# A change to a kernel

A Trainium2 kernel in raw Bass. Each change is traced through the code before it is run; then its result is given, and at the end why.

## The inputs

From the reference program:

~~~python
kernel_name = 'mk_xattn_ffn_d2_seqx_r8_d1ad93'
~~~

The reference program's inputs, by name, type and shape:

~~~text
x: float32 [4, 256, 256]
ctx_1024: float32 [4, 256, 128]
mask_BxS2_bf1: bool [4, 256]
L0_xattn_in_proj_w: float32 [256, 128]
L0_xattn_conv_w: float32 [256, 4]
L0_xattn_conv_b: float32 [256]
L0_xattn_x_proj_w: float32 [40, 256]
L0_xattn_dt_proj_w: float32 [256, 8]
L0_xattn_dt_proj_b: float32 [256]
L0_xattn_A_log: float32 [256, 16]
L0_xattn_D: float32 [256]
L0_ffn_gate_w: float32 [32, 256]
L0_ffn_w_gate_proj: float32 [32, 96, 256]
L0_ffn_w_up_proj: float32 [32, 96, 256]
L0_ffn_w_down_proj: float32 [32, 256, 96]
L1_xattn_Wq: float32 [256, 2048]
L1_xattn_Wk: float32 [128, 1024]
L1_xattn_Wv: float32 [128, 1024]
L1_xattn_Wo: float32 [2048, 256]
L1_ffn_centroids: float32 [16, 256]
L1_ffn_gate_bias: float32 [16]
L1_ffn_wg_s: float32 [256, 256]
L1_ffn_wu_s: float32 [256, 256]
L1_ffn_wd_s: float32 [256, 256]
L1_ffn_wg: float32 [16, 256, 128]
L1_ffn_wu: float32 [16, 256, 128]
L1_ffn_wd: float32 [16, 128, 256]
~~~

## The kernel

This version passes the check below. Parts that the changes do not touch are left out, as marked.

~~~python
from contextlib import ExitStack
import concourse.bass as bass
from concourse import mybir
F32 = mybir.dt.float32
F32R = mybir.dt.float32r
U8 = mybir.dt.uint8
ALU = mybir.AluOpType
ACT = mybir.ActivationFunctionType
AX_X = mybir.AxisListType.X
P = 128
BATCHES, SEQ, WIDTH = 4, 256, 256
TOKENS = BATCHES * SEQ
CHUNKS = TOKENS // P
HALVES = 2
HT = TOKENS // HALVES
HC = CHUNKS // HALVES
HB = BATCHES // HALVES
WH = WIDTH // P
# ... lines 19 to 22 left out
E1, I1, TOP1 = 16, 128, 2
# ... lines 24 to 28 left out
HEADS, KV_HEADS, HD = 16, 8, 128
GROUP = HEADS // KV_HEADS
# ... lines 31 to 47 left out
BLOCKS = HT * TOP1 // P + E1 - 1
PAIRS = (BLOCKS + 1) // 2
ROUNDS = HALVES * PAIRS
# ... lines 51 to 59 left out
        self.engine, self.sem, self.passed = engine, sem, {}
    def wait_ge(self, name, count):
        if count > self.passed.get(name, 0):
            self.engine.wait_ge(self.sem(name), count)
            self.passed[name] = count
# ... lines 65 to 76 left out
def build(nc, x, ctx_t, key_mask, in_proj_t, ssm_small, x_proj_t, dt_proj_t, gate_t, centroids_t, gate_bias,
          ffn0_w, attn_proj_w, attn_out_w, ffn1_w, out):
    stack = ExitStack()
    with stack:
        sem = Signals(nc, stack)
        top, region_of = [(nc.sbuf_base + 63) // 64 * 64], {}
        def place(name, shape, dtype=F32):
            size = 1
            for n in shape[1:]:
                size *= n
            size *= 1 if dtype == U8 else 4
            t = nc.alloc_sbuf_tensor_at(name, shape, dtype, offset=top[0])
            region_of[name] = top[0]
            top[0] += (size + 31) // 32 * 32
            return t
# ... lines 92 to 94 left out
        x_tok = place("x_tok", [P, CHUNKS, WIDTH])
# ... lines 96 to 114 left out
        x_norm = place("x_norm", [P, HC, WIDTH])
# ... lines 116 to 119 left out
        logits = place("logits", [P, HC, E0])
# ... lines 121 to 124 left out
        route_t = place("route_t", [E0, HT])
# ... lines 126 to 131 left out
        top[0] = region_of["hidden0_hi"]
        fold_raw = [place(f"fold_raw{i}", [P, PIECE + WO_PIECE]) for i in range(2)]
        assert top[0] <= region_of["route_bc0"]
        top[0] = region_of["route_bc0"]
        fold_t = [place(f"fold_t{i}", [P, PIECE]) for i in range(2)]
        assert top[0] <= end
        top[0] = region_of["w2_hi"]
        fold_sb = [place(f"fold_sb{i}", [P, 2 * WO_PIECE]) for i in range(2)]
        assert top[0] <= region_of["gated0"]
        top[0] = region_of["gated0"]
# ... lines 142 to 144 left out
        top[0] = region_of["hidden2_lo"]
# ... lines 146 to 155 left out
        top[0] = end
# ... lines 157 to 169 left out
        for i, parts in enumerate((("u_sb", "delta"), ("delta_u", "z_gate"))):
            pair = []
# ... lines 172 to 176 left out
        top[0] = shared_region
        ctx_hi = place("ctx_hi", [P, TOKENS], F32R)
        ctx_lo = place("ctx_lo", [P, TOKENS], F32R)
        mask_bias = place("mask_bias", [P, BATCHES, SEQ])
# ... lines 181 to 188 left out
        attention_end = top[0]
        top[0] = region_of["gated0"]
        q_split = [split_pair(f"q_t{i}", [P, HT]) for i in range(4)]
        assert top[0] <= shared_region
        top[0] = (nc.sbuf_usable_end - 4 * E1 * PIECE) // 32 * 32
        assert top[0] >= attention_end
        experts = place("experts", [P, E1 * 3, WIDTH])
        experts_end = top[0]
        top[0] = region_of["xt_whole"]
# ... lines 198 to 203 left out
        weight_of = [place(f"weight_of{h}", [P, TOP1, HC]) for h in range(HALVES)]
        ends = place("ends", [P, TOP1 + 1, HC])
        slot_of_token = [place(f"slot_of_token{h}", [P, TOP1, HC], I32) for h in range(HALVES)]
        blocks_of = place("blocks_of", [P, E1])
        base_of = place("base_of", [P, E1])
        numbers = place("numbers", [P, BLOCKS])
        compared = place("compared", [P, 8, E1])
# ... lines 211 to 225 stand in the diff
        bank = [banks[:, i, :] for i in range(8)]
        decay_bank = [banks[:, 2 + EH * i:2 + EH * (i + 1), :] for i in range(2)]
        bc_dram = nc.dram_tensor("bc_scratch", (2 * DS, TOKENS), F32).ap()
        fold_dram = nc.dram_tensor("fold_scratch", (KV_HEADS, P, 2 * WO_PIECE), F32).ap()
        route_dram = [nc.dram_tensor(f"route_scratch{h}", (E0, HT), F32).ap() for h in range(HALVES)]
        slots_dram = [nc.dram_tensor(f"slots_scratch{h}", (BLOCKS * P, WIDTH), F32).ap() for h in range(HALVES)]
# ... lines 232 to 241 left out
        GROUPS, HEAD_UNITS = len(groups), len(heads)
        units0 = [(c, h) for h in range(HALVES) for c in range(FFN0_CHUNKS)]
        units1 = [(c, h) for h in range(HALVES) for c in range(SHARED_CHUNKS)]
        U0, U1 = len(units0), len(units1)
        units = [(0, c, h) for c, h in units0] + [(1, c, h) for c, h in units1]
        routed = [layer == 0 for layer, c, _ in units]
# ... lines 248 to 292 left out
        def half_and_pair(r):
            return divmod(r, PAIRS)
        def blocks_in(r):
            return min(2, BLOCKS - 2 * (r % PAIRS))
        def rows_of(dram, r):
# ... lines 298 to 304 stand in the diff
            return min(u for u, (n, _, h) in enumerate(units) if (n, h) == (layer, half))
        def ffn0_segments(c):
# ... lines 307 to 321 left out
        def half_of(k):
            return k % 2
# ... lines 324 to 351 left out
        def _(e):
            at = Waits(e, sem)
            held, misc_taken = {}, [0]
            def take(b, freed):
                if b in held:
                    at.wait_ge(*held[b])
                held[b] = freed
                return bank[b]
            def misc(key, freed, ring=(0, 1)):
                b = bank_of[key] = ring[misc_taken[0] % 2]
                misc_taken[0] += 1
                return take(b, freed)
# ... lines 364 to 420 left out
                last.then_inc(sem("acc_turn"), 1)
            def turn_x(k, w, ring=(0, 1)):
                at.wait_ge("x_norm", k - 1)
                ps = misc(("xt", k, w), ("xt_lo", 2 * (k - 2) + w + 1), ring)
                for j in range(HC):
                    last = e.transpose(ps[:, j * P:(j + 1) * P], x_norm[:, j, w * P:(w + 1) * P], identity[:, :])
                last.then_inc(sem("x_turn"), 1)
            def route_logits_whole():
                at.wait_ge("xt_whole", WH)
                at.wait_ge("ld_late", 64)
                ps = misc(("logits", 0), ("route_t", 1), (2, 3))
# ... lines 432 to 443 stand in the diff
                last.then_inc(sem("logits"), 1)
            def turn_logits(k, ring=(0, 1)):
                r = router_of(k)
                n = E0 if r < 2 else E1
                at.wait_ge("route_t", r + 1)
                freed = ("logits_kept", r + 1) if r < 2 else ("affinity", r - 1)
                ps = misc(("logits_t", r), freed, ring)
                for j in range(HC):
                    last = e.transpose(ps[:, j * n:(j + 1) * n], route_t[0:n, j * P:(j + 1) * P], identity[0:n, 0:n])
                last.then_inc(sem("logits_turn"), 1)
            def turn_route(k, ring=(0, 1)):
                r = router_of(k)
                n = E0 if r < 2 else E1
                at.wait_ge("route_w", r + 1)
                ps = misc(("route", r), ("route_rows", r + 1), ring)
                for j in range(HC):
                    last = e.transpose(ps[0:n, j * P:(j + 1) * P], route_w[:, j, 0:n], identity[:, :])
                last.then_inc(sem("route_turn"), 1)
            def gate_up_whole(u):
                w = w_whole[u % WHOLE_SLOTS]
                at.wait_ge(f"ld_whole{u % WHOLE_SLOTS}", 16 * (u // WHOLE_SLOTS + 1))
                at.wait_ge("xt_whole", WH)
# ... lines 466 to 472 left out
            def down_whole(u):
# ... lines 474 to 481 left out
                last.then_inc(sem("down"), 1)
            def gate_up(u):
# ... lines 484 to 498 left out
            def down(u):
# ... lines 500 to 508 left out
                for w in range(WH):
                    b = acc_banks(k)[w]
                    ps = take(b, (f"acc_copy{w}", k - 3)) if first else bank[b]
                    cut = slice(2 * WIDTH + w * P, 2 * WIDTH + (w + 1) * P)
                    last = product3(e, ps[:, :], hi[:, cut], lo[:, cut], s_hi[:, :], s_lo[:, :], first, final)
                last.then_inc(sem("down"), 1)
            def spread_route(u):
                at.wait_ge("route_rows", 1)
                at.wait_ge("consts", 7)
# ... lines 518 to 528 stand in the diff
                    e.matmul(ps[:, j * E1:HC * E1], every[:, :], flat[:, 0:(HC - j) * E1], start=False, stop=False)
                for j in range(HC):
                    last = e.matmul(ps[:, HC * E1:(HC + 1) * E1], every[:, :], sel[:, j, :], start=False,
                                    stop=j == HC - 1)
                last.then_inc(sem("places"), 1)
            def transition(k, step, ring=(0, 1)):
# ... lines 535 to 550 stand in the diff
                at.wait_ge(f"ld_fold{g % 2}", 32 * (g // 2 + 1))
                for k, (b, n) in enumerate(zip(fold_banks(2 * g), (4, 2))):
                    ps = take(b, ("fold_t", 2 * g + k + 1))
# ... lines 554 to 629 left out
            def project(g, q):
                if g >= GROUPS:
                    return
                half, kv = groups[g]
                at.wait_ge("w_lo", nth_split(proj_piece[g]))
                hi, lo = w_split[split_slot[proj_piece[g]]]
                at.wait_ge("xt_lo", xt_turned(4 + half))
                ps = misc(("q", g, q), ("q_lo", GROUP * g + q + 1))
                for w in range(WH):
                    cut = slice((q * WH + w) * CTX, (q * WH + w + 1) * CTX)
                    last = product3(e, ps[:, :], hi[:, cut], lo[:, cut], xt_hi[half][:, w, :],
                                    xt_lo[half][:, w, :], w == 0, w == WH - 1)
                last.then_inc(sem("q"), 1)
            def scores(i):
# ... lines 644 to 654 left out
                last.then_inc(sem("scores"), 1)
            def turn_probs(i):
                at.wait_ge("normed", i + 1)
                ps = take(6, ("probs_t_lo", i + 1))
                for s in range(2):
                    for r in range(2):
                        last = e.transpose(ps[:, s * SEQ + r * P:s * SEQ + (r + 1) * P],
                                           probs[i % 3][:, r, s * P:(s + 1) * P], identity[:, :])
                last.then_inc(sem("probs_turn"), 1)
            def head_output(i):
                half, kv, q, b = heads[i]
                g, j = i // (GROUP * HB), i // HB
                at.wait_ge("ctx_tok_lo", HALVES)
                at.wait_ge("probs_t_lo", i + 1)
                p_hi, p_lo = probs_t[i % 2]
                ps = take(7, ("head_lo", j + 1)) if b == 0 else bank[7]
                for s in range(2):
                    t = (half * HB + b) * (SEQ // P) + s
                    last = product3(e, ps[:, b * SEQ:(b + 1) * SEQ], ctx_tok_hi[:, t, :], ctx_tok_lo[:, t, :],
                                    p_hi[:, s, :], p_lo[:, s, :], s == 0, s == 1)
                last.then_inc(sem("head"), 1)
            def project_out(i):
# ... lines 677 to 684 left out
                first, final = (kv, q) == (0, 0), (kv, q) == (KV_HEADS - 1, GROUP - 1)
                for w in range(WH):
                    ps = take(2 + w, (f"acc_copy{w}", 6 + half - 3)) if first else bank[2 + w]
# ... lines 688 to 712 stand in the diff
                    return
                h, pair = half_and_pair(r)
                at.wait_ge("expert_of", h + 1)
                for j in range(blocks_in(r)):
                    expert[r, j] = e.value_load(expert_of[h][0:1, 2 * pair + j:2 * pair + j + 1],
                                                min_val=0, max_val=E1 - 1)
            def turn_slots(r):
                if r >= ROUNDS:
# ... lines 721 to 727 stand in the diff
                                           slots_in[r % 3][:, j, w * P:(w + 1) * P], identity[:, :])
                last.then_inc(sem("slots_turn"), 1)
            def gate_up_slots(r):
                at.wait_ge("ld_experts", 16 * E1)
                at.wait_ge("slots_t", r + 1)
                ps = take(4 + r % 2, ("slots_hid", r + 1))
                for j in range(blocks_in(r)):
                    for w in range(WH):
                        last = e.matmul(ps[:, j * WIDTH:(j + 1) * WIDTH].rearrange("p (k i) -> p k i", k=2),
                                        slots_t[r % 2][:, w, j * P:(j + 1) * P],
                                        experts[:, bass.ds(expert[r, j] * 3, 2), w * P:(w + 1) * P],
                                        start=w == 0, stop=w == WH - 1)
                last.then_inc(sem("slots_gate_up"), 1)
            def turn_hid(r):
                if not 0 <= r < ROUNDS:
                    return
                at.wait_ge("slots_hid", r + 1)
# ... lines 745 to 747 left out
                last.then_inc(sem("hid_turn"), 1)
            def down_slots(r):
                if not 0 <= r < ROUNDS:
                    return
                at.wait_ge("hid_t", r + 1)
                ps = take(2 + r % 2, ("slots_out", r + 1))
                for j in range(blocks_in(r)):
                    last = e.matmul(ps[:, j * WIDTH:(j + 1) * WIDTH], hid_t[r % 2][:, j * P:(j + 1) * P],
# ... lines 756 to 788 stand in the diff
            transition(9, 2, (4, 5))
        @block.scalar
        def _(e):
            at = Waits(e, sem)
            def copy(out, source, name):
                e.activation(out, source, ACT.Copy).then_inc(sem(name), 1)
# ... lines 795 to 898 left out
                last.then_inc(sem("x_norm"), 1)
# ... lines 900 to 913 left out
            def activate_gate(u):
                at.wait_ge("gate", u + 1)
                if u >= 2:
                    at.wait_ge("mul", muls[u - 2])
                    at.wait_ge("hid", u - 1)
                e.activation(gated[u % 2][:, :], bank[4 + 2 * (u % 2)][:, :], ACT.Silu).then_inc(sem("silu"), 1)
            def round_hidden(u):
                if whole(u):
                    return
                at.wait_ge("hid", u + 1)
                at.wait_ge("down", u - 2)
                copy(hidden_split[u % 3][0][:, :], bank[5 + 2 * (u % 2)][:, :], "hid_hi")
# ... lines 926 to 1016 left out
            def round_projected(g, q):
                if g < GROUPS:
                    j = GROUP * g + q
                    at.wait_ge("q", j + 1)
                    at.wait_ge("scores", HB * (j - 3))
# ... lines 1022 to 1026 left out
            def round_head(i):
                if heads[i][3] == HB - 1:
# ... lines 1029 to 1031 left out
                    copy(head_out[j % 2][0][:, :], bank[7][:, :], "head_hi")
            def soften(i):
                at.wait_ge("masked", 2 * i + 2)
                at.wait_ge("probs_turn", i - 2)
                for r in range(2):
# ... lines 1037 to 1042 stand in the diff
            for i in range(HEAD_UNITS + 4):
                if 0 <= i - 2 < HEAD_UNITS:
                    round_probs(i - 2)
                if i < HEAD_UNITS:
# ... lines 1047 to 1049 left out
                if i < HEAD_UNITS and i % HB == 0:
                    round_projected(i // (GROUP * HB) + 1, i // HB % GROUP)
                if i in split_in_attention:
                    round_weights(split_in_attention[i])
                if 3 <= i <= 8:
# ... lines 1055 to 1095 stand in the diff
            at = Waits(e, sem)
            own = Chain(at, "vector_chain")
# ... lines 1098 to 1117 left out
            def find_variance(h):
                own.settle()
                for j in range(HC):
                    own.step(e.bn_aggr(mean_var[h][:, j, :], stats[h][:, j, :]))
                own.settle()
                e.tensor_scalar(rstd[h][:, :], mean_var[h][:, :, 1], LN_EPS, None, ALU.add).then_inc(sem("var"), 1)
            def normalise_x(k):
# ... lines 1125 to 1128 left out
                if k == 7:
                    at.wait_ge("scattered0", 16 * TOP1 * HC)
# ... lines 1131 to 1133 left out
                last.then_inc(sem("x_norm"), 1)
            def find_x_shift(k):
                h = half_of(k)
                at.wait_ge("rstd", k + 1)
                at.wait_ge("x_norm", k - 2)
                e.scalar_tensor_tensor(out=x_shift[:, :], in0=mean_var[h][:, :, 0], scalar=-1.0, in1=rstd[h][:, :],
                                       op0=ALU.mult, op1=ALU.mult).then_inc(sem("shift"), 1)
            def find_z_shift(h):
                at.wait_ge("rstd", h + 1)
                e.scalar_tensor_tensor(out=z_shift[:, h * HC:(h + 1) * HC], in0=mean_var[h][:, :, 0], scalar=-1.0,
                                       in1=rstd[h][:, :], op0=ALU.mult, op1=ALU.mult).then_inc(sem("shift"), 1)
# ... lines 1145 to 1270 left out
            def count_blocks(k):
# ... lines 1272 to 1285 left out
                e.scalar_tensor_tensor(out=place_of[:, :, :], in0=base_of[:, :].unsqueeze(1).broadcast_to([P, HC, E1]),
                                       scalar=float(P), in1=ps[:, 0:HC * E1].rearrange("p (j n) -> p j n", j=HC),
                                       op0=ALU.mult, op1=ALU.add).then_inc(sem("base"), 1)
                at.wait_ge("base", r - 1)
# ... lines 1290 to 1292 left out
            def find_slots(k):
# ... lines 1294 to 1299 left out
                e.tensor_scalar(slot_of_token[h][:, :, :], ends[:, 0:TOP1, :], -1.0, None,
                                ALU.add).then_inc(sem("slot_of"), 1)
            def find_expert_of(k):
# ... lines 1303 to 1312 left out
                e.tensor_scalar(expert_of[h][:, :], begun[:, :], -1.0, None, ALU.add).then_inc(sem("expert_of"), 1)
            def find_weights(k):
                h = half_of(k)
                own.settle()
                at.wait_ge("route_w", router_of(k) + 1)
                for m in range(TOP1):
                    own.step(e.tensor_tensor(chosen[:, :, :], place_of[:, :, :],
                                             ends[:, m, :].unsqueeze(2).broadcast_to([P, HC, E1]), ALU.is_equal))
                    own.settle()
                    own.step(e.tensor_tensor(chosen[:, :, :], chosen[:, :, :], route_w[:, :, 0:E1], ALU.mult))
                    own.settle()
                    own.step(e.tensor_reduce(weight_of[h][:, m, :], chosen[:, :, :], AX_X, ALU.add))
                    own.settle()
            def move_route(k):
# ... lines 1327 to 1329 left out
                e.tensor_copy(route_t[0:n, :], bank[bank_of["route", r]][0:n, :]).then_inc(sem("route_rows"), 1)
            def copy_acc(k):
                at.wait_ge(*finished(k))
                at.wait_ge("acc_turn", 2 * (k - 4))
# ... lines 1334 to 1339 stand in the diff
                        chunk_stats(half_of(k), 2 * pair + l)
            def transition(k, step):
# ... lines 1342 to 1358 left out
                if step == 12:
                    count_blocks(k)
# ... lines 1361 to 1367 stand in the diff
                g, h = gated[u % 2][:, :], bank[5 + 2 * (u % 2)][:, :]
                if whole(u):
                    e.tensor_tensor(h, g, h, ALU.mult).then_inc(sem("mul"), 1)
# ... lines 1371 to 1375 left out
                    at.wait_ge("down", u - 2)
                    e.tensor_tensor(hidden_whole[u % 3][:, :], h, route_bc[route_slot[u]][:, :],
                                    ALU.mult).then_inc(sem("hid"), 1)
                elif routed[u]:
                    e.tensor_tensor(h, g, h, ALU.mult).then_inc(sem("mul"), 1)
                    at.wait_ge("mul", muls[u])
                    at.wait_ge(f"ld_route{route_slot[u]}", route_landed[u])
                    e.tensor_tensor(h, h, route_bc[route_slot[u]][:, :], ALU.mult).then_inc(sem("hid"), 1)
                else:
                    e.scalar_tensor_tensor(out=h, in0=g, scalar=SHARED_RATIO, in1=h, op0=ALU.mult,
                                           op1=ALU.mult).then_inc(sem("hid"), 1)
            def rest_hidden(u):
                if whole(u):
                    return
                hi, lo = hidden_split[u % 3]
                at.wait_ge("hid_hi", nth_pair(u))
                split_rest(lo[:, :], bank[5 + 2 * (u % 2)][:, :], hi[:, :], "hid_lo")
# ... lines 1393 to 1401 left out
            e.tensor_scalar(decay[:, :, :], decay[:, :, :], -1.0, None, ALU.mult).then_inc(sem("decay_neg"), 1)
            at.wait_ge("conv", 2 * HALVES)
# ... lines 1404 to 1438 left out
            for u in range(U0):
# ... lines 1440 to 1446 left out
                if u == U0 - 8:
                    at.wait_ge("ld_late", 64)
                    e.tensor_scalar(mask_bias[:, :, :], mask_u8[:, :, :], 1.0, -MASKED, ALU.subtract,
                                    ALU.mult).then_inc(sem("mask_bias"), 1)
                    e.tensor_reduce(any_valid[:, :], mask_u8[:, :, :], AX_X, ALU.max).then_inc(sem("mask_bias"), 1)
# ... lines 1452 to 1482 left out
            def mask_scores(i):
                half, kv, q, b = heads[i]
                at.wait_ge("scores", i + 1)
                at.wait_ge("mask_bias", 1)
# ... lines 1487 to 1495 left out
            def rest_head(i):
                if heads[i][3] == HB - 1:
                    j = i // HB
# ... lines 1499 to 1504 stand in the diff
            for i in range(HEAD_UNITS + 4):
                if i < HEAD_UNITS:
                    mask_scores(i)
                if 0 <= i - 2 < HEAD_UNITS:
# ... lines 1509 to 1511 left out
                if 0 <= i - 3 < HEAD_UNITS:
                    rest_head(i - 3)
                if i < HEAD_UNITS and i % HB == 0:
                    rest_projected(i // (GROUP * HB) + 1, i // HB % GROUP)
                if 3 <= i <= 8:
# ... lines 1517 to 1592 stand in the diff
            own = Chain(at, "gpsimd_chain")
            def scale_norm(h, count):
# ... lines 1595 to 1626 left out
            def scan_drive(h, n):
# ... lines 1628 to 1633 left out
                e.tensor_tensor(drive[i % 2][:, :, :], delta_u[:, h, :, :],
                                b_rows[i % 3][:, :].unsqueeze(1).broadcast_to([P, EH, HT]),
                                ALU.mult).then_inc(sem("drive"), 1)
# ... lines 1637 to 1646 left out
            def make_sort_consts():
# ... lines 1648 to 1652 left out
                e.affine_select(out=earlier[:, :], in_=earlier[:, :], compare_op=ALU.is_ge, fill=0.0, base=-1,
# ... lines 1654 to 1668 stand in the diff
                at.wait_ge("routed", h * HC * TOP1)
                for m in range(TOP1):
                    for j in range(HC):
                        e.indirect_dma_start(
                            back[m * HC + j][:, :], None, outs_dram[h],
                            bass.IndirectOffsetOnAxis(slot_of_token[h][:, m, j:j + 1], 0)
                        ).then_inc(sem(f"back{m}"), 16)
            for u in range(U0):
# ... lines 1677 to 1683 left out
                if u == U0 - 8:
                    at.wait_ge("ctx_hi", 1)
# ... lines 1686 to 1689 left out
            def normalise(i):
                half, kv, q, b = heads[i]
                t = half * HB + b
                at.wait_ge("mask_bias", 2)
# ... lines 1694 to 1697 left out
                e.tensor_tensor(probs[i % 3][:, :, :], probs[i % 3][:, :, :],
                                row_scale[i % 3][:, :].unsqueeze(2).broadcast_to([P, 2, SEQ]),
                                ALU.mult).then_inc(sem("normed"), 1)
            for i in range(HEAD_UNITS + 4):
                if i < HEAD_UNITS:
# ... lines 1703 to 1705 left out
                if i == 5:
# ... lines 1707 to 1716 stand in the diff
        def _(e):
            at = Waits(e, sem)
            def load(dst, src, name):
                e.dma_start(dst, src).then_inc(sem(name), 16)
            def fetch(p):
                if p >= PIECES:
                    return
                if p < WHOLE:
                    at.wait_ge("down", p - WHOLE_SLOTS + 1)
# ... lines 1726 to 1752 left out
            def store_route(k):
                r = router_of(k)
                at.wait_ge("route_rows", r + 1)
                e.dma_start(route_dram[half_of(k)], route_t[0:E0, :]).then_inc(sem("route_stored"), 16)
# ... lines 1757 to 1780 left out
            def store_out(k, pair):
                t = half_of(k) * HC + 2 * pair
                at.wait_ge("added", 2 * (k - 4) + pair + 1)
                at.wait_ge("routed", (k - 8) * TOP1 * HC + HC + 2 * pair + 2)
                e.dma_start(out_dram[:, t:t + 2, :], x_tok[:, t:t + 2, :]).then_inc(sem("out_stored"), 16)
# ... lines 1786 to 1845 left out
            def clear_slots(h):
                at.wait_ge("sort_consts", 1)
                e.dma_start(slots_dram[h].rearrange("(b p) w -> p b w", p=P),
                            nothing[:, :].unsqueeze(1).broadcast_to([P, BLOCKS, WIDTH])).then_inc(sem("cleared"), 16)
            def load_expert(x):
                at.wait_ge("y_added", 2 * HALVES)
                load(experts[:, 3 * x:3 * x + 3, :].rearrange("p k n -> p (k n)"), ffn1_w[SHARED_CHUNKS + x], "ld_experts")
# ... lines 1853 to 1859 stand in the diff
            def store_slots(r):
                if not 0 <= r < ROUNDS:
                    return
                at.wait_ge("slots_out", r + 1)
                e.dma_start(rows_of(outs_dram, r),
                            slots_out[r % 3][:, 0:blocks_in(r), :]).then_inc(sem(f"outs_stored{r % 3}"), 16)
# ... lines 1866 to 1873 left out
                    load_expert(EXPERT_LOADS[i])
# ... lines 1875 to 1886 stand in the diff
            at.wait_ge("route_stored", 16 * HALVES)
# ... lines 1888 to 1937 left out
~~~

## The check

Each version is built for the chip and then run in the instruction-level simulator with its race detector on. The run must end, and the outputs must be finite and agree with the reference within bounds. A version can fail by a data race, a semaphore race, a deadlock, NaN or inf, wrong values, a read of memory that it has not written, or a refusal by the build. The simulator fills memory that was never written with NaN and refuses most reads of bytes that still belong to an earlier tile. The race detector takes semaphore waits and drains, with what follows from them, as order. Queue order serves between TensorE's matmuls and transposes, except in the row-tile case below; on another engine it does not order a compute instruction's write after an earlier compute instruction's read, whatever the distance. It also counts as data races, when nothing orders them, two engines on one PSUM bank and 32-partition quadrant, reads included; two matmuls from different row tiles of one tiling mode into one bank and quadrant; and two Pool instructions in which different Q7 cores both read or both write the same 16 partitions, the cores being counted from each operand's start partition. A wait on an engine's compute instruction covers its earlier compute instructions. Most reads of SBUF or PSUM bytes last written under another tensor's name are refused, padding included.

## Change 1, to the kernel above

~~~diff
--- before.py
+++ after.py
@@ -211,15 +211,19 @@
         begun = place("begun", [P, BLOCKS])
         expert_of = [place(f"expert_of{h}", [P, BLOCKS], I32) for h in range(HALVES)]
         assert top[0] <= region_of["acc_sb"]
-        top[0] = region_of["mask_bias"]
+        top[0] = attention_end
         slots_in = [place(f"slots_in{i}", [P, 2, WIDTH]) for i in range(3)]
-        slots_t = [place(f"slots_t{i}", [P, WH, 2 * P]) for i in range(2)]
+        assert top[0] <= region_of["experts"]
+        top[0] = region_of["ctx_hi"]
         slots_gate = [place(f"slots_gate{i}", [P, 2, I1]) for i in range(2)]
         slots_hid = [place(f"slots_hid{i}", [P, 2, I1]) for i in range(2)]
         hid_t = [place(f"hid_t{i}", [P, 2 * P]) for i in range(2)]
+        assert top[0] <= region_of["mask_bias"]
+        top[0] = region_of["mask_bias"]
+        slots_t = [place(f"slots_t{i}", [P, WH, 2 * P]) for i in range(2)]
         slots_out = [place(f"slots_out{i}", [P, 2, WIDTH]) for i in range(3)]
         back = [place(f"back{i}", [P, WIDTH]) for i in range(TOP1 * HC)]
-        assert top[0] <= region_of["experts"]
+        assert top[0] <= attention_end
         top[0] = max(attention_end, experts_end)
         assert max(scan_end, top[0]) <= nc.sbuf_usable_end, (scan_end, top[0], nc.sbuf_usable_end)
         banks = stack.enter_context(nc.psum_tensor("bank", [P, 8, 512], F32))
@@ -298,7 +302,6 @@
             h, pair = half_and_pair(r)
             n = blocks_in(r)
             return dram[h][2 * pair * P:(2 * pair + n) * P, :].rearrange("(j p) w -> p j w", p=P)
-        GATHER_AFTER = {PAIRS + 3: 0, ROUNDS + 2: 1}
         def last_of(layer, half):
             return max(u for u, (n, _, h) in enumerate(units) if (n, h) == (layer, half))
         def first_of(layer, half):
@@ -432,12 +435,12 @@
                 for w in range(WH):
                     last = e.matmul(ps[0:E0, :], gate_raw[:, w, :], xt_whole[:, w, :], start=w == 0, stop=w == WH - 1)
                 last.then_inc(sem("logits"), 1)
-            def route_logits(k):
+            def route_logits(k, ring=(0, 1)):
                 r, half = router_of(k), half_of(k)
                 n, w_hi, w_lo = (E0, gate_hi, gate_lo) if r < 2 else (E1, cent_hi, cent_lo)
                 at.wait_ge("xt_lo", xt_turned(k))
                 at.wait_ge("gates_split", 4)
-                ps = misc(("logits", r), ("route_t", r + 1))
+                ps = misc(("logits", r), ("route_t", r + 1), ring)
                 for w in range(WH):
                     last = product3(e, ps[0:n, :], w_hi[:, w, :], w_lo[:, w, :], xt_hi[half][:, w, :],
                                     xt_lo[half][:, w, :], w == 0, w == WH - 1)
@@ -518,11 +521,11 @@
                 ps = take(2 + u, ("early_route", u + 1))
                 e.matmul(ps[:, :], route_pick[:, u * P:(u + 1) * P], route_t[:, :],
                          start=True, stop=True).then_inc(sem("spread"), 1)
-            def count_earlier(k):
+            def count_earlier(k, ring=(0, 1)):
                 r = router_of(k)
                 at.wait_ge("sel", r - 1)
                 at.wait_ge("sort_consts", 5)
-                ps = misc(("places", r), ("base", r - 1))
+                ps = misc(("places", r), ("base", r - 1), ring)
                 flat = sel[:, :, :].rearrange("p j n -> p (j n)")
                 e.matmul(ps[:, 0:HC * E1], earlier[:, :], flat, start=True, stop=False)
                 for j in range(1, HC):
@@ -535,16 +538,16 @@
                 if step in (1, 2):
                     turn_acc(k, step - 1, ring)
                 if step in (5, 6):
-                    turn_x(k, step - 5)
+                    turn_x(k, step - 5, ring)
                 if step == 7:
-                    route_logits(k)
+                    route_logits(k, ring)
                 if step == 8:
-                    turn_logits(k)
+                    turn_logits(k, ring)
                 if step == 11:
                     if router_of(k) < 2:
-                        turn_route(k)
+                        turn_route(k, ring)
                     else:
-                        count_earlier(k)
+                        count_earlier(k, ring)
             def fold_turn(g):
                 raw = fold_raw[g % 2]
                 at.wait_ge("consts", 3)
@@ -688,25 +691,6 @@
                     cut = slice(q * WIDTH + w * P, q * WIDTH + (w + 1) * P)
                     last = product3(e, ps[:, :], hi[:, cut], lo[:, cut], h_hi[:, :], h_lo[:, :], first, final)
                 last.then_inc(sem("out"), 1)
-            for q in range(GROUP):
-                project(0, q)
-            for i in range(HEAD_UNITS + 4):
-                if i < HEAD_UNITS:
-                    scores(i)
-                if 0 <= i - 2 < HEAD_UNITS:
-                    turn_probs(i - 2)
-                if 0 <= i - 3 < HEAD_UNITS:
-                    head_output(i - 3)
-                if 0 <= i - 4 < HEAD_UNITS:
-                    project_out(i - 4)
-                if i < HEAD_UNITS and i % HB == 0:
-                    project(i // (GROUP * HB) + 1, i // HB % GROUP)
-                if 3 <= i <= 8:
-                    transition(5, i - 2, (2, 3))
-                if HEAD_UNITS // 2 + 3 <= i < HEAD_UNITS // 2 + 15:
-                    transition(6, i - HEAD_UNITS // 2 - 3)
-                if i == HEAD_UNITS:
-                    gate_up(U0)
             expert = {}
             def find_experts(r):
                 if r >= ROUNDS:
@@ -721,7 +705,7 @@
                     return
                 n = blocks_in(r)
                 at.wait_ge(f"ld_slots{r % 3}", 16 * (r // 3 + 1))
-                ps = take(6, ("slots_t", r + 1))
+                ps = take(0, ("slots_t", r + 1))
                 for j in range(n):
                     for w in range(WH):
                         last = e.transpose(ps[:, (w * 2 + j) * P:(w * 2 + j + 1) * P],
@@ -756,33 +740,56 @@
                                     experts[:, bass.ds(expert[r, j] * 3 + 2, 1), :].rearrange("p a n -> p (a n)"),
                                     start=True, stop=True)
                 last.then_inc(sem("slots_down"), 1)
-            gate_up(U0 + 1)
-            transition(7, 1)
-            down(U0)
-            transition(7, 2)
-            find_experts(0)
-            turn_slots(0)
-            down(U0 + 1)
-            for r in range(ROUNDS + 2):
+            for q in range(GROUP):
+                project(0, q)
+            for i in range(HEAD_UNITS + 4):
+                if i < HEAD_UNITS:
+                    scores(i)
+                if 0 <= i - 2 < HEAD_UNITS:
+                    turn_probs(i - 2)
+                if 0 <= i - 3 < HEAD_UNITS:
+                    head_output(i - 3)
+                if 0 <= i - 4 < HEAD_UNITS:
+                    project_out(i - 4)
+                if i < HEAD_UNITS and i % HB == 0:
+                    project(i // (GROUP * HB) + 1, i // HB % GROUP)
+                if 3 <= i <= 8:
+                    transition(5, i - 2, (2, 3) if i <= 4 else (0, 1))
+                if HEAD_UNITS // 2 + 3 <= i < HEAD_UNITS // 2 + 15:
+                    transition(6, i - HEAD_UNITS // 2 - 3)
+                if i == HEAD_UNITS:
+                    find_experts(0)
+                    turn_slots(0)
+                if i == HEAD_UNITS + 1:
+                    find_experts(1)
+                    gate_up_slots(0)
+                    turn_slots(1)
+            routing = (1, 6)
+            for r in range(1, ROUNDS + 2):
                 find_experts(r + 1)
                 turn_slots(r + 1)
                 if r < ROUNDS:
                     gate_up_slots(r)
                 turn_hid(r - 1)
-                if r == ROUNDS:
-                    gate_up(U0 + 2)
-                if r == ROUNDS + 1:
-                    gate_up(U0 + 3)
+                if r >= ROUNDS:
+                    gate_up(U0 + r - ROUNDS)
                 down_slots(r - 2)
                 if r == 1:
-                    transition(7, 5)
-                    transition(7, 6)
-                if r in (2, 3):
-                    transition(7, r + 5)
-                if r == 5:
-                    transition(7, 11)
-                if r in (6, 7):
-                    transition(8, r - 5)
+                    transition(7, 1, routing)
+                    transition(7, 2, routing)
+                if r == 2:
+                    transition(7, 5, routing)
+                    transition(7, 6, routing)
+                if r in (3, 4):
+                    transition(7, r + 4, routing)
+                if r == 6:
+                    transition(7, 11, routing)
+            down(U0)
+            gate_up(U0 + 2)
+            down(U0 + 1)
+            gate_up(U0 + 3)
+            transition(8, 1, (2, 3))
+            transition(8, 2, (2, 3))
             down(U0 + 2)
             down(U0 + 3)
             transition(9, 1, (4, 5))
@@ -1037,6 +1044,22 @@
                     last = e.activation(probs[i % 3][:, r, :], scores_sb[i % 2][:, r, :], ACT.Exp, scale=-1.0,
                                         bias=row_min[i % 2][:, r:r + 1], accum_out=row_sum[i % 3][:, r:r + 1])
                 last.then_inc(sem("exp"), 1)
+            def copy_slots(r):
+                if r >= ROUNDS:
+                    return
+                at.wait_ge("slots_turn", r + 1)
+                at.wait_ge("slots_gate_up", r - 1)
+                n = blocks_in(r) * P
+                copy(slots_t[r % 2][:, :, 0:n], bank[0][:, :].rearrange("p (w s) -> p w s", w=WH)[:, :, 0:n], "slots_t")
+            def activate_slots(r):
+                if r >= ROUNDS:
+                    return
+                at.wait_ge("slots_gate_up", r + 1)
+                at.wait_ge("slots_hid", r - 1)
+                n = blocks_in(r)
+                e.activation(slots_gate[r % 2][:, 0:n, :],
+                             bank[4 + r % 2][:, :].rearrange("p (j k i) -> p j k i", j=2, k=2)[:, 0:n, 0, :],
+                             ACT.Silu).then_inc(sem("slots_silu"), 1)
             copy_acc(5)
             for q in range(GROUP):
                 round_projected(0, q)
@@ -1055,41 +1078,28 @@
                     transition(5, i - 2)
                 if HEAD_UNITS // 2 + 3 <= i < HEAD_UNITS // 2 + 15:
                     transition(6, i - HEAD_UNITS // 2 - 3)
-            def copy_slots(r):
-                if r >= ROUNDS:
-                    return
-                at.wait_ge("slots_turn", r + 1)
-                at.wait_ge("slots_gate_up", r - 1)
-                n = blocks_in(r) * P
-                copy(slots_t[r % 2][:, :, 0:n], bank[6][:, :].rearrange("p (w s) -> p w s", w=WH)[:, :, 0:n], "slots_t")
-            def activate_slots(r):
-                if r >= ROUNDS:
-                    return
-                at.wait_ge("slots_gate_up", r + 1)
-                at.wait_ge("slots_hid", r - 1)
-                n = blocks_in(r)
-                e.activation(slots_gate[r % 2][:, 0:n, :],
-                             bank[4 + r % 2][:, :].rearrange("p (j k i) -> p j k i", j=2, k=2)[:, 0:n, 0, :],
-                             ACT.Silu).then_inc(sem("slots_silu"), 1)
+                if i == HEAD_UNITS:
+                    copy_slots(0)
+                if i == HEAD_UNITS + 1:
+                    activate_slots(0)
+                    copy_slots(1)
             copy_acc(7)
-            activate_gate(U0)
-            round_hidden(U0)
-            activate_gate(U0 + 1)
-            round_hidden(U0 + 1)
-            copy_slots(0)
-            for r in range(ROUNDS + 2):
+            for r in range(1, ROUNDS + 2):
                 copy_slots(r + 1)
                 activate_slots(r)
-                if r == 0:
-                    transition(8, 0)
-                if r == 1:
+                if r == 2:
                     transition(7, 5)
                     transition(7, 6)
-                if r in (2, 3):
-                    transition(7, r + 5)
+                if r in (3, 4):
+                    transition(7, r + 4)
                 if r >= ROUNDS:
-                    activate_gate(U0 + 2 + r - ROUNDS)
-                    round_hidden(U0 + 2 + r - ROUNDS)
+                    activate_gate(U0 + r - ROUNDS)
+                    round_hidden(U0 + r - ROUNDS)
+            activate_gate(U0 + 2)
+            transition(8, 0)
+            round_hidden(U0 + 2)
+            activate_gate(U0 + 3)
+            round_hidden(U0 + 3)
             transition(9, 0)
         @block.vector
         def _(e):
@@ -1334,6 +1344,8 @@
                 e.tensor_copy(acc_sb[:, 1, :], bank[acc_banks(k)[1]][:, :]).then_inc(sem("acc_copy1"), 1)
             def add_acc(k, pair):
                 at.wait_ge("acc_turn", 2 * (k - 4) + pair + 1)
+                if k >= 8:
+                    at.wait_ge("routed", (k - 7) * TOP1 * HC)
                 add_to_x(half_of(k) * HC + 2 * pair, bank_of["acc", k, pair], "added", 2 * (k - 4) + pair + 1)
                 if k < 8:
                     for l in range(2):
@@ -1361,7 +1373,6 @@
                     find_slots(k)
                 if step == 13:
                     find_expert_of(k)
-                    find_weights(k)
             def multiply_hidden(u):
                 at.wait_ge("silu", u + 1)
                 at.wait_ge("up", u + 1)
@@ -1499,6 +1510,40 @@
                     hi, lo = head_out[j % 2]
                     at.wait_ge("head_hi", j + 1)
                     split_rest(lo[:, :], bank[7][:, :], hi[:, :], "head_lo")
+            def multiply_slots(r):
+                if r >= ROUNDS:
+                    return
+                n = blocks_in(r)
+                at.wait_ge("slots_silu", r + 1)
+                at.wait_ge("hid_turn", r - 1)
+                e.tensor_tensor(slots_hid[r % 2][:, 0:n, :], slots_gate[r % 2][:, 0:n, :],
+                                bank[4 + r % 2][:, :].rearrange("p (j k i) -> p j k i", j=2, k=2)[:, 0:n, 1, :],
+                                ALU.mult).then_inc(sem("slots_hid"), 1)
+            def copy_hid(r):
+                if not 0 <= r < ROUNDS:
+                    return
+                n = blocks_in(r) * P
+                at.wait_ge("hid_turn", r + 1)
+                at.wait_ge("slots_down", r - 1)
+                e.tensor_copy(hid_t[r % 2][:, 0:n], bank[7][:, 0:n]).then_inc(sem("hid_t"), 1)
+            def keep_slots(r):
+                if not 0 <= r < ROUNDS:
+                    return
+                n = blocks_in(r)
+                at.wait_ge("slots_down", r + 1)
+                at.wait_ge(f"outs_stored{r % 3}", 16 * (r // 3))
+                e.tensor_copy(slots_out[r % 3][:, 0:n, :].rearrange("p j w -> p (j w)"),
+                              bank[2 + r % 2][:, 0:n * WIDTH]).then_inc(sem("slots_out"), 1)
+            def add_routed(h):
+                for m in range(TOP1):
+                    at.wait_ge(f"back{m}", 16 * HC * (h + 1))
+                    for j in range(HC):
+                        i = m * HC + j
+                        if m > 0:
+                            at.wait_ge("routed", h * HC * TOP1 + j + 1)
+                        e.scalar_tensor_tensor(out=x_tok[:, h * HC + j, :], in0=back[i][:, :],
+                                               scalar=weight_of[h][:, m, j:j + 1], in1=x_tok[:, h * HC + j, :],
+                                               op0=ALU.mult, op1=ALU.add).then_inc(sem("routed"), 1)
             copy_acc(5)
             for q in range(GROUP):
                 rest_projected(0, q)
@@ -1517,76 +1562,49 @@
                     transition(5, i - 2)
                 if HEAD_UNITS // 2 + 3 <= i < HEAD_UNITS // 2 + 17:
                     transition(6, i - HEAD_UNITS // 2 - 3)
-            def multiply_slots(r):
-                if r >= ROUNDS:
-                    return
-                n = blocks_in(r)
-                at.wait_ge("slots_silu", r + 1)
-                at.wait_ge("hid_turn", r - 1)
-                e.tensor_tensor(slots_hid[r % 2][:, 0:n, :], slots_gate[r % 2][:, 0:n, :],
-                                bank[4 + r % 2][:, :].rearrange("p (j k i) -> p j k i", j=2, k=2)[:, 0:n, 1, :],
-                                ALU.mult).then_inc(sem("slots_hid"), 1)
-            def copy_hid(r):
-                if not 0 <= r < ROUNDS:
-                    return
-                n = blocks_in(r) * P
-                at.wait_ge("hid_turn", r + 1)
-                at.wait_ge("slots_down", r - 1)
-                e.tensor_copy(hid_t[r % 2][:, 0:n], bank[7][:, 0:n]).then_inc(sem("hid_t"), 1)
-            def keep_slots(r):
-                if not 0 <= r < ROUNDS:
-                    return
-                n = blocks_in(r)
-                at.wait_ge("slots_down", r + 1)
-                at.wait_ge(f"outs_stored{r % 3}", 16 * (r // 3))
-                e.tensor_copy(slots_out[r % 3][:, 0:n, :].rearrange("p j w -> p (j w)"),
-                              bank[2 + r % 2][:, 0:n * WIDTH]).then_inc(sem("slots_out"), 1)
-            def add_routed(h):
-                for m in range(TOP1):
-                    at.wait_ge(f"back{m}", 16 * HC * (h + 1))
-                    for j in range(HC):
-                        i = m * HC + j
-                        if m > 0:
-                            at.wait_ge("routed", h * HC * TOP1 + j + 1)
-                        e.scalar_tensor_tensor(out=x_tok[:, h * HC + j, :], in0=back[i][:, :],
-                                               scalar=weight_of[h][:, m, j:j + 1], in1=x_tok[:, h * HC + j, :],
-                                               op0=ALU.mult, op1=ALU.add).then_inc(sem("routed"), 1)
+                if i == HEAD_UNITS // 2 + 18:
+                    find_weights(6)
+                if i == HEAD_UNITS + 2:
+                    multiply_slots(0)
             copy_acc(7)
-            multiply_hidden(U0)
-            add_acc(7, 0)
-            rest_hidden(U0)
-            multiply_hidden(U0 + 1)
-            add_acc(7, 1)
-            rest_hidden(U0 + 1)
-            find_variance(half_of(7))
-            for r in range(ROUNDS + 2):
+            for r in range(1, ROUNDS + 2):
                 multiply_slots(r)
                 copy_hid(r - 1)
-                if r == 0:
-                    transition(8, 0)
+                if r == 1:
+                    transition(7, 1)
+                    transition(7, 2)
+                    transition(7, 3)
+                if r == 2:
                     transition(7, 4)
                 keep_slots(r - 2)
-                if r == 1:
+                if r == 2:
                     transition(7, 5)
                     transition(7, 6)
-                if r == 4:
+                if r == 5:
                     transition(7, 9)
                     transition(7, 10)
-                if r == 5:
+                if r == 6:
                     transition(7, 12)
-                if r in (6, 7):
-                    transition(8, r - 5)
                 if r == 8:
                     transition(7, 13)
+                if r == 10:
+                    find_weights(7)
                 if r == PAIRS + 7:
                     add_routed(0)
                 if r >= ROUNDS:
-                    multiply_hidden(U0 + 2 + r - ROUNDS)
-                    rest_hidden(U0 + 2 + r - ROUNDS)
+                    multiply_hidden(U0 + r - ROUNDS)
+                    rest_hidden(U0 + r - ROUNDS)
+            multiply_hidden(U0 + 2)
+            transition(8, 0)
+            rest_hidden(U0 + 2)
+            multiply_hidden(U0 + 3)
+            rest_hidden(U0 + 3)
+            transition(8, 1)
+            transition(8, 2)
             transition(9, 0)
+            add_routed(1)
             transition(9, 1)
             transition(9, 2)
-            add_routed(1)
         @block.gpsimd
         def _(e):
             at = Waits(e, sem)
@@ -1654,15 +1672,13 @@
                                 pattern=[[1, P]], channel_multiplier=-1).then_inc(sem("sort_consts"), 1)
                 e.iota(numbers[:, :], pattern=[[1, BLOCKS]], base=1, channel_multiplier=0,
                        allow_small_or_imprecise_dtypes=True).then_inc(sem("sort_consts"), 1)
-            def scatter_x(h):
+            def scatter_x(h, i):
+                m, j = divmod(i, HC)
                 at.wait_ge("x_norm", 5 + h)
                 at.wait_ge("slot_of", h + 1)
                 at.wait_ge("cleared", 16 * HALVES)
-                for m in range(TOP1):
-                    for j in range(HC):
-                        e.indirect_dma_start(
-                            slots_dram[h], bass.IndirectOffsetOnAxis(slot_of_token[h][:, m, j:j + 1], 0),
-                            x_norm[:, j, :], None).then_inc(sem(f"scattered{h}"), 16)
+                e.indirect_dma_start(slots_dram[h], bass.IndirectOffsetOnAxis(slot_of_token[h][:, m, j:j + 1], 0),
+                                     x_norm[:, j, :], None).then_inc(sem(f"scattered{h}"), 16)
             def gather_outs(h):
                 for i in range(3):
                     at.wait_ge(f"outs_stored{i}", 16 * (((h + 1) * PAIRS - i + 2) // 3))
@@ -1707,10 +1723,11 @@
                     scale_norm(1, 6)
                 if i == HEAD_UNITS // 2 + 6:
                     scale_norm(0, 7)
-                if i == HEAD_UNITS // 2 + 17:
-                    scatter_x(0)
+                if 0 <= i - HEAD_UNITS // 2 - 17 < TOP1 * HC:
+                    scatter_x(0, i - HEAD_UNITS // 2 - 17)
             scale_norm(1, 8)
-            scatter_x(1)
+            for i in range(TOP1 * HC):
+                scatter_x(1, i)
             gather_outs(0)
             gather_outs(1)
         @block.sync
@@ -1853,7 +1870,6 @@
             def load_slots(r):
                 if r >= ROUNDS:
                     return
-                at.wait_ge("out", HEADS * HALVES)
                 at.wait_ge(f"scattered{r // PAIRS}", 16 * TOP1 * HC)
                 at.wait_ge("slots_turn", r - 2)
                 load(slots_in[r % 3][:, 0:blocks_in(r), :], rows_of(slots_dram, r), f"ld_slots{r % 3}")
@@ -1875,12 +1891,11 @@
             for r in range(3):
                 load_slots(r)
             for r in range(ROUNDS + 2):
+                load_slots(r + 3)
                 store_slots(r - 2)
-                load_slots(r + 3)
-                if r in (PAIRS + 9, PAIRS + 10):
-                    store_out(8, r - PAIRS - 9)
-            for pair in range(HC // 2):
-                store_out(9, pair)
+            for k in (8, 9):
+                for pair in range(HC // 2):
+                    store_out(k, pair)
             at.wait_ge("bc_stored", 16 * HALVES)
             for i in range(2):
                 at.wait_ge(f"fold_stored{i}", 16 * KV_HEADS // 2)
~~~

### Trace

**Step 1. Hunks in order.**
- Layout: `slots_in` goes to `attention_end`; `slots_gate`, `slots_hid` and `hid_t` go over `ctx_hi`/`ctx_lo`; `slots_t`, `slots_out` and `back` start at `mask_bias`. Three asserts replace one.
- `GATHER_AFTER` is removed.
- `route_logits`, `count_earlier` and transition steps 5 to 11 take `ring`.
- TensorE: `turn_slots` uses bank 0. Rounds 0 and part of 1 enter attention at i=64, 65. Routing uses ring (1, 6). Shared units U0 to U0+3 move to the end.
- ScalarE, VectorE: helpers move up, calls are reordered, `find_weights` leaves step 13, and `add_acc` waits on `routed`.
- Pool: `scatter_x(h, i)` issues one DMA per call.
- Sync: `load_slots` drops the `out` wait, loads precede stores, and `store_out` comes last.

**Step 2. Sizes.** BLOCKS = 8+15 = 23, PAIRS = 12, ROUNDS = 24, HEAD_UNITS = 64. Gate, hid and hid_t take 2048 B each, 6144 B in all, against 8192 B of ctx_hi+ctx_lo. `slots_t` takes 2×2048 = 4096 B, exactly `mask_bias` (4×256×4). `slots_out` + `back` = 6144+8192 = 14336 B over attention scratch. The scratch declarations and the gap from `attention_end` to `experts` (6144 B needed) are left out, so these totals cannot be formed.

**Step 3. slots_t over mask_bias.** ScalarE writes `slots_t[0]` at i=64 while VectorE may still be masking? The copy waits `slots_turn` 1. ScalarE's earlier `soften(63)` waited `at.wait_ge("masked", 2 * i + 2)` = 128, the last mask addition. Its call sits in lines left out, but it belongs to i < 64. `slots_t[1]` comes later still. Ordered.

**Step 4. slots_gate over ctx_hi.** `scores` plausibly reads ctx_hi/lo up to i=63. `activate_slots(0)` waits `slots_gate_up` 1, incremented at PE i=65 after scores(63), and a wait on a PE instruction covers earlier ones. `multiply_slots(0)` waits `slots_silu` 1, hence the same. `copy_hid(0)` waits `hid_turn` 1, later again.

**Step 5. slots_out and back.** `keep_slots(0)` waits `slots_down` 1, from PE r=2, after every head_output and project_out. PE had by then waited on `normed`, `probs_t_lo` and `head_lo`, so the ScalarE, VectorE and Pool readers of the scratch have finished. `back` waits on outs_stored, further on.

**Step 6. slots_in without the out wait.** It no longer overlies attention tensors, since it starts at `attention_end`. Earlier scan users precede attention, and `scattered0` ≥ 128 follows slot_of from transition 6. Reuse: load(r) waits `slots_turn` r-2, so turn(r-3) has read the slot. Each `ld_slots` semaphore has one DMA in flight.

**Step 7. PE at i=64, 65.** `find_experts(0)` needs expert_of 1, from vector step 13 at i=48. `turn_slots(0)` needs ld_slots0, from the Pool scatters at i=49..56. Does PE starve ScalarE? At scalar i=64 `round_probs(62)` runs first and `copy_slots(0)` comes last, and PE has turned probs 62 by then. At i=65 PE's `gate_up_slots(0)` needs slots_t 1, from scalar i=64; `turn_slots(1)` takes bank 0 with held ("slots_t", 1). Scalar i=65 runs round_probs(63) before `activate_slots(0)`. Vector i=66 is last in its iteration. No cycle shows here. Sync's items before load_slots(0) are partly left out.

**Step 8. Banks.** `take` records owners in PE order, so bank 0 passes from misc to slots under its wait. Bank 6 passes from probs (probs_t_lo 64) to routing, then to gate_up(U0+1) at r=25. Bank 7 goes from head_lo to hid, then to U0+1. Banks 4 and 5 go from scores to slots, then to U0. Do readers follow the ring? `move_route` and `add_acc` use `bank_of`; misc's alternation already makes that necessary elsewhere. For k=5, steps 1 and 2 (i=3, 4) keep (2,3) and later steps use (0,1), as before. Any k=4 calls with a ring are left out.

**Step 9. Routing of half 1.** r=1: acc turns, vector 1, 2, 3. r=2: vector 4, then 5 and 6 on all three engines. r=3: logits; scalar 7. r=4: turn. Vector 9, 10 at r=5; PE 11 at r=6; vector 12 at r=6, 13 at r=8. PE needs expert_of 2 at r=11 (find_experts(12)). Normalise 7 waits `scattered0` 128, met in attention. All producers come earlier.

**Step 10. Sync order.** At index 9 load_slots(12) waits `scattered1` in front of store_slots(7). Stores up to 6 are out; keep_slots(10), at vector r=12, needs store 7. The slot_of 2 that unblocks scattered1 comes from vector r=6, so it arrives. At a middle index 13, load(16) needs slots_turn 14, from PE r=12; PE down_slots(10) needs hid_t 11 and, of slots_out, only 9. At index 25 only store(23) remains.

**Step 11. find_weights.** Does the delay to i=50 lose `place_of`, `ends` or `route_w`? Half 1 rewrites them only from r=5, on the same engine after the trailing `own.settle()`. `find_weights(7)` at r=10 follows step 13, before any consumer: add_routed(0) is at r=19 and add_routed(1) near the end. The first settle there covers the chain.

**Step 12. x_tok.** add_routed(0) at r=19 waits back0 64. gather_outs(0) needs four stores per semaphore, rounds 0..11, at sync index 13. `add_acc(8)` waits routed 8 and add_acc(9) waits 16, so these read-after-write pairs are ordered. add_routed(1) now reads the result of add_acc(7), covered by find_variance's settle after the stats. `store_out` waits `added` 9..12, now the final write, whose instructions waited on `routed`. back reuse waits routed 8.

**Step 13. Shared tail.** `units1` has h outermost, so U0 and U0+1 are half 0 and finish acc 8. PE: down(U0), gate_up(U0+2), down(U0+1), gate_up(U0+3), transition 8. Scalar: activate U0+2, copy acc 8 (needs down(U0+1)), round U0+2. Vector: multiply U0+2, copy acc, rest, U0+3, add 8. gate_up(U0+3) needs banks 6 and 7, freed by activate_gate(U0+1) and rest_hidden(U0+1) at r=25. If acc 9 uses banks 2, 3, it waits `added` 10, which vector yields before transition(9,0). add_routed(1) needs only stores and gathers. No cycle.

**Step 14. Weighing.** No fault was met. What stays open is unseen: the fit of `slots_in` before `experts`, sync's position before load_slots(0), and hidden ring callers. The riskiest new access is ScalarE's write of `slots_t[0]` over `mask_bias` at i=64, closed by soften's `at.wait_ge("masked", 2 * i + 2)`. The forecast is a pass.

Verdict before the run: it passes the check (chance of passing: 80 in 100).

### Result

The version passed the check. It also gave the right result on a Trainium2 chip.

## Why change 1 passed

A near version failed with a data race:

~~~text
RaceCondition: Single-core race (core 0)
READ(x_tok_50) without proper synchronization with prior op WRITE(x_tok_50) which is DVE instruction #1013, but this READ is only synchronized with DVE instructions through #1012.
[cut]
~~~

From that version to this one:

~~~diff
--- before.py
+++ after.py
@@ -1345,4 +1345,6 @@
             def add_acc(k, pair):
                 at.wait_ge("acc_turn", 2 * (k - 4) + pair + 1)
+                if k >= 8:
+                    at.wait_ge("routed", (k - 7) * TOP1 * HC)
                 add_to_x(half_of(k) * HC + 2 * pair, bank_of["acc", k, pair], "added", 2 * (k - 4) + pair + 1)
                 if k < 8:
~~~

The weakest place is `x_tok` on VectorE. The change puts `add_routed(1)` ahead of `transition(9, 1)` and `transition(9, 2)`, so `add_acc(9, pair)` now reads chunks that `add_routed(1)` has just written.

What keeps it right is `at.wait_ge("routed", (k - 7) * TOP1 * HC)`: 1×2×4 = 8 for k=8 and 16 for k=9, which is every `routed` increment of that half.

The near version lacks only that wait. Its message says a read of `x_tok` is synchronized through DVE #1012 while the write is #1013. Inside `add_routed(1)` the last wait, at m=1, j=3, is for `routed` 8+3+1 = 12. That covers m=0, j=3. The 13th increment is m=1, j=0, which writes chunk 4, and `add_acc(9, 0)` reads chunks 4 and 5. The pair is therefore likely those two; the message does not name the reader.

The `acc_turn` wait does not help for k=9, because TensorE's shared units rest on VectorE work issued before `add_routed(1)`.

The rule comes from the message and from the Trainium skill's VectorE page: queue order and DRAIN do not make a same-engine read-after-write safe; a semaphore does. The near version on a chip: not run.

The kernel before the change called `add_routed(1)` after both, so this read did not follow that write.

The trace in hindsight. The forecast was right. Step 12 decided it: "add_acc(8) waits routed 8 and add_acc(9) waits 16" recounts correctly, and it is the very wait whose absence failed. Step 14 nevertheless named `slots_t[0]` as the riskiest access.

Step 12's cover by `find_variance` rests on the left-out body of transition step 3. Steps 2, 3, 4, 5, 7, 8 and 13 also lean on left-out lines: the scratch layout, soften's call, the scores operands, sync's earlier items, hidden ring callers and the acc banks. The pass settles the fit of `slots_in`, the absence of a deadlock and the ring callers for the checker, and the chip run gave the right result.

To carry over. When a change moves one VectorE read-modify-write of a tensor in front of another on the same tensor, check that a wait or an explicit drain orders the later one after the last write of the earlier loop that it overlaps, since waits inside that loop may cover only part of its writes.
